# A change to a kernel

A Trainium2 kernel in raw Bass. Each change is traced through the code before it is run; then its result is given, and at the end why.

## The inputs

From the reference program:

~~~python
kernel_name = 'mk_lm_tower_d2_tok_ids512_r4_ac5a49'
~~~

The reference program's inputs, by name, type and shape:

~~~text
x: int32 [64, 128]
L0_tok_emb: float32 [8000, 128]
L0_tok_pos: float32 [1, 1024, 128]
L0_tok_ln1_s: float32 [2, 128]
L0_tok_ln1_b: float32 [2, 128]
L0_tok_Wqk: float32 [2, 128, 128]
L0_tok_Wv: float32 [2, 128, 128]
L0_tok_Wo: float32 [2, 128, 128]
L0_tok_rots: float32 [2, 8, 4, 16, 32]
L0_tok_ln2_s: float32 [2, 128]
L0_tok_ln2_b: float32 [2, 128]
L0_tok_W1: float32 [2, 128, 512]
L0_tok_b1: float32 [2, 512]
L0_tok_W2: float32 [2, 512, 128]
L0_tok_b2: float32 [2, 128]
L0_attn_f_in_proj: float32 [512, 128]
L0_attn_f_conv_w: float32 [256, 1, 2]
L0_attn_f_conv_b: float32 [256]
L0_attn_f_x_proj: float32 [40, 256]
L0_attn_f_dt_w: float32 [256, 8]
L0_attn_f_dt_b: float32 [256]
L0_attn_f_A_log: float32 [256, 16]
L0_attn_f_Dskip: float32 [256]
L0_attn_f_out_proj: float32 [128, 256]
L0_attn_b_in_proj: float32 [512, 128]
L0_attn_b_conv_w: float32 [256, 1, 2]
L0_attn_b_conv_b: float32 [256]
L0_attn_b_x_proj: float32 [40, 256]
L0_attn_b_dt_w: float32 [256, 8]
L0_attn_b_dt_b: float32 [256]
L0_attn_b_A_log: float32 [256, 16]
L0_attn_b_Dskip: float32 [256]
L0_attn_b_out_proj: float32 [128, 256]
L0_attn_ffn_w1: float32 [512, 128]
L0_attn_ffn_b1: float32 [512]
L0_attn_ffn_w2: float32 [128, 512]
L0_attn_ffn_b2: float32 [128]
L0_attn_ln1_g: float32 [128]
L0_attn_ln1_b: float32 [128]
L0_attn_ln2_g: float32 [128]
L0_attn_ln2_b: float32 [128]
L0_ffn_router_w: float32 [128, 8]
L0_ffn_router_b: float32 [8]
L0_ffn_w1: float32 [8, 128, 512]
L0_ffn_b1: float32 [8, 512]
L0_ffn_w2: float32 [8, 512, 128]
L0_ffn_b2: float32 [8, 128]
L1_attn_W_Q: float32 [8, 64, 128]
L1_attn_W_K: float32 [8, 64, 128]
L1_attn_W_V: float32 [8, 64, 128]
L1_attn_W_O: float32 [128, 512]
L1_ffn_and_w1: float32 [160, 160]
L1_ffn_and_b1: float32 [160]
L1_ffn_and_w2: float32 [160, 160]
L1_ffn_and_b2: float32 [160]
L1_ffn_or_w1: float32 [160, 160]
L1_ffn_or_b1: float32 [160]
L1_ffn_or_w2: float32 [160, 160]
L1_ffn_or_b2: float32 [160]
L1_ffn_xor_w1: float32 [160, 160]
L1_ffn_xor_b1: float32 [160]
L1_ffn_xor_w2: float32 [160, 160]
L1_ffn_xor_b2: float32 [160]
~~~

## The kernel

This version passes the check below. Parts that the changes do not touch are left out, as marked.

~~~python
from contextlib import ExitStack
import numpy as np
import concourse.bass as bass
from concourse import mybir
F32 = mybir.dt.float32
BF16 = mybir.dt.bfloat16
I32 = mybir.dt.int32
ALU = mybir.AluOpType
ACT = mybir.ActivationFunctionType
AX_X = mybir.AxisListType.X
NSEQ, L, D = 64, 128, 128
SEQS = 4
T = SEQS * L
NG = NSEQ // SEQS
V = 8000
TH, TDH = 8, 16
DI, DS, DTR = 256, 16, 8
HALVES = DI // 128
NE = 8
FF = 512
NF = FF // 128
AH, ADH = 8, 64
NIB = ((16, 0, 0), (48, 1, 0), (32, 0, 1), (64, 1, 1))
GE, RESULT = 160, 64
OUT_LO, OUT_HI = 80, 96
TINY = 1e-18
ROUND = 12582912.0
END = 1 << 20
BODY_MAIN = 209
TOK0 = 400
TAIL_STEPS = list(range(100, 157)) + list(range(200, 248)) + list(range(300, 325))
TOKEN_STEPS = list(range(TOK0, TOK0 + 72))
DIR, SCAN = 90, 13
WEIGHT = [1.0 for k in range(BODY_MAIN)]
SHARE = [sum(WEIGHT[:k + 1]) / sum(WEIGHT) for k in range(BODY_MAIN)]
BLOB = (
    [("ident", 128), ("mean", 128), ("headsum", 128), ("pos", L),
     ("wqk0", 128), ("wqk1", 128), ("wv0", 128), ("wv1", 128), ("wo0", 128), ("wo1", 128)]
    + [(f"tw1_{l}", FF) for l in range(2)] + [(f"tw2_{l}", FF) for l in range(2)]
    + [(f"{d}in", 2 * DI) for d in "fb"] + [(f"{d}xbc", HALVES * 96) for d in "fb"]
    + [(f"{d}xdt", HALVES * DTR) for d in "fb"] + [(f"{d}dtw", DI) for d in "fb"]
    + [(f"{d}out", HALVES * 128) for d in "fb"] + [(f"{d}alog", HALVES * DS) for d in "fb"]
    + [("mw1", FF), ("mw2", FF)]
    + [("router", NE), ("routerb", NE), ("before", NE * NE), ("ew1", NE * FF), ("ew2", NE * FF)]
    + [("aq", AH * ADH), ("ak", AH * ADH), ("av", AH * ADH), ("ao", 4 * 128), ("keep", 128), ("push", 128)]
    + [("nibval", 64), ("opsel", 64), ("lw1", 3 * 128 + 96), ("lw2", 6 * 128), ("lw2t", 6 * 128)]
)
COLS = (
    ["eps", "one", "tiny", "small", "mask16", "neg16", "c0"]
    + [f"t{n}{l}" for n in ("l1s", "l1b", "l2s", "l2b", "b2") for l in range(2)]
    + [f"tb1_{l}{c}" for l in range(2) for c in range(NF)]
    + [f"{d}{n}{h}" for d in "fb" for n in ("w0", "w1", "cb", "dtb", "dsk") for h in range(HALVES)]
    + [f"mb1_{c}" for c in range(NF)] + ["mb2", "mg1", "mn1", "mg2", "mn2"]
    + [f"eb1_{e}{c}" for e in range(NE) for c in range(NF)] + [f"eb2_{e}" for e in range(NE)]
    + [f"lb1_{o}" for o in range(4)] + [f"lb2_{o}" for o in range(3)] + ["digit"]
)
AT, n = {}, 0
for name, width in BLOB:
    AT[name] = (n, width)
    n += width
NBLOB = n
COL = {name: i for i, name in enumerate(COLS)}
BITS = [("bcast", 2 * DS * 128), ("fieldcum", 128), ("opcode", 128), ("anyop", 128), ("mark", 128)]
BAT, n = {}, 0
for name, width in BITS:
    BAT[name] = (n, width)
    n += width
NBITS = n
def build(nc, ids_d, emb_d, blob_d, cols_d, bits_d, out_d, groups=NG):
    ctx = ExitStack()
    def sb(name, shape, dt=F32):
        return ctx.enter_context(nc.sbuf_tensor(name, shape, dt))
    W = sb("weights", [128, NBLOB])
    COLT = sb("columns", [128, len(COLS)])
    SEL = sb("selections", [128, NBITS], BF16)
    NEGA = sb("neg_a", [128, 2 * HALVES * DS])
    def w(name, rows=128, a=0, n=None, p0=0):
        at, width = AT[name]
        return W[p0:p0 + rows, at + a:at + a + (width if n is None else n)]
    def col(name, rows=128):
        return COLT[0:rows, COL[name]:COL[name] + 1]
    def sel(name, rows=128, a=0, n=128):
        return SEL[0:rows, BAT[name][0] + a:BAT[name][0] + a + n]
    h_next, h_cur = sb("h_next", [128, T]), sb("h_cur", [128, T])
    h1, h1c = sb("h1", [128, T]), sb("h1c", [128, T])
    m_xin, m_xr, m_x1 = sb("m_xin", [128, T]), sb("m_xr", [128, T]), sb("m_x1", [128, T])
    m_xc, m_sq, m_rs = sb("m_xc", [128, T]), sb("m_sq", [128, T]), sb("m_rs", [128, T])
    m_u = sb("m_u", [128, HALVES, T])
    m_g = sb("m_gate", [128, HALVES, T])
    m_dt = sb("m_dt", [128, HALVES, T])
    m_dtu = sb("m_dtu", [128, HALVES, T])
    m_s = [sb(f"m_s{i}", [128, HALVES, T]) for i in range(3)]
    m_e, m_l, m_d = m_s
    hs = m_s[0]
    dbu = [m_s[1], m_s[2]]
    da = sb("decay", [128, 2, HALVES, T])
    hc = sb("h_times_c", [128, 2, HALVES, T])
    bs = sb("b_rows", [128, 2, T])
    bc3 = sb("bc_parts", [96, T], BF16)
    mid = hc[0:96, 0, 0].bitcast(BF16)[:, 0:T]
    dtr = hc[0:DTR, 0, 1]
    side = sb("side", [128, 25, T])
    s_xc, s_sq, s_rs, s_xn = (side[:, i] for i in range(4))
    idx = sb("id_tile", [128, SEQS], I32)
    idxf = sb("ids_f", [128, 2, SEQS])
    idx2 = sb("row_tile", [128, SEQS], I32)
    small = sb("small", [128, 64])
    bank = [ctx.enter_context(nc.psum_tensor(f"bank{i}", [128, T], F32)) for i in range(8)]
    A, B, C = bank[5], bank[6], bank[7]
    class Semaphores(dict):
        def __missing__(self, name):
            self[name] = ctx.enter_context(nc.semaphore(name))
            return self[name]
    s = Semaphores()
    count = {}
    def tick(ins, name):
        count[name] = count.get(name, 0) + 1
        ins.then_inc(s[name], 1)
        return count[name]
    def link(eng, ins, name):
        eng.wait_ge(s[name], tick(ins, name))
    set_up = ExitStack()
    done = {x: set_up.enter_context(nc.semaphore("set_" + x)) for x in ("cols", "bits", "stage", "w", "a", "v0", "v0s", "c0", "nega", "c0s")}
    with nc.Block() as block:
        @block.sync
        def _(sp):
            sp.dma_start(COLT[:, :], cols_d).then_inc(done["cols"], 16)
            stage = m_s[0][:, :, :].rearrange("p a t -> p (a t)")
            for i in range(0, NBITS, 1024):
                k = min(1024, NBITS - i)
                if i:
                    sp.wait_ge(done["bits"], i // 1024)
                sp.dma_start(stage[:, 0:k], bits_d[:, i:i + k]).then_inc(done["stage"], 16)
            sp.dma_start(W[:, :], blob_d).then_inc(done["w"], 16)
        @block.scalar
        def _(act):
            stage = m_s[0][:, :, :].rearrange("p a t -> p (a t)")
            for i in range(0, NBITS, 1024):
                k = min(1024, NBITS - i)
                act.wait_ge(done["stage"], 16 * (i // 1024 + 1))
                nc.scalar.activation(SEL[:, i:i + k], stage[:, 0:k], ACT.Copy).then_inc(done["bits"], 1)
            act.wait_ge(done["w"], 16)
            n = 2 * HALVES * DS
            nc.scalar.activation(NEGA[:, :], W[:, AT["falog"][0]:AT["falog"][0] + n], ACT.Exp).then_inc(done["a"], 1)
        @block.tensor
        def _(pe):
            pe.wait_ge(done["w"], 16)
            pe.wait_ge(done["cols"], 16)
            nc.tensor.matmul(A[:, 0:1], w("wv0"), col("tl1b0"), start=True, stop=True).then_inc(done["v0"], 1)
            pe.wait_ge(done["v0s"], 1)
            nc.tensor.matmul(A[:, 1:2], w("wo0"), small[:, 0:1], start=True, stop=True).then_inc(done["c0"], 1)
        @block.vector
        def _(dve):
            dve.wait_ge(done["a"], 1)
            nc.vector.tensor_scalar(NEGA[:, :], NEGA[:, :], -1.0, None, ALU.mult).then_inc(done["nega"], 1)
            dve.wait_ge(done["v0"], 1)
            nc.vector.tensor_copy(small[:, 0:1], A[:, 0:1]).then_inc(done["v0s"], 1)
            dve.wait_ge(done["c0"], 1)
            nc.vector.tensor_copy(col("c0"), A[:, 1:2]).then_inc(done["c0s"], 1)
    numbers = sorted(x.num for x in done.values())
    nc.vector.sem_clear(range(numbers[0], numbers[-1] + 1))
    nc.all_engine_barrier()
    set_up.close()
    def body(g_token, do_main, do_tail, g_out, do_token):
        count.clear()
        class Steps:
            def __init__(self, parts):
                self.gen = (t for part in parts for t in part)
                self.at = next(self.gen, END)
            def upto(self, t):
                while self.at <= t:
                    self.at = next(self.gen, END)
        def drive(main, token, tail):
            side_steps = (TAIL_STEPS if do_tail else []) + (TOKEN_STEPS if do_token else [])
            q = Steps(([tail()] if do_tail else []) + ([token()] if do_token else []))
            if do_main:
                m = Steps([main()])
                for k in range(BODY_MAIN):
                    m.upto(k)
                    q.upto(side_steps[int(len(side_steps) * SHARE[k]) - 1])
                m.upto(END - 1)
            q.upto(END - 1)
        TQ = 3 if do_tail else 0
        block = nc.Block()
        with block:
            @block.tensor
            def _(pe):
                mm = nc.tensor.matmul
                def ln(p, q, t0, x, ready, bk):
                    yield t0
                    pe.wait_ge(s[ready[0]], ready[1])
                    tick(mm(bk[:, :], w("mean"), x, start=True, stop=True), p + "mean")
                    yield t0 + 3
                    pe.wait_ge(s[p + "sq"], q + 1)
                    tick(mm(bk[:, :], w("mean"), s_sq if p != "m_" else m_sq[:, :], start=True, stop=True), p + "var")
                def ffn(p, q, t0, x, w1, w2, gbuf, hb, yb, ready):
                    for c in range(NF + 1):
                        yield t0 + 2 * c
                        if c == 0:
                            pe.wait_ge(s[ready[0]], ready[1])
                        if c < NF:
                            if c >= 2:
                                pe.wait_ge(s[p + "g"], q * NF + c - 1)
                            tick(mm(hb[c % 2][:, :], w(w1, a=128 * c, n=128), x, start=True, stop=True), p + "h")
                        if c:
                            pe.wait_ge(s[p + "g"], q * NF + c)
                            tick(mm(yb[:, :], w(w2, a=128 * (c - 1), n=128), gbuf[:, (c - 1) % 2],
                                    start=(c == 1), stop=(c == NF)), p + "y")
                def token():
                    emb = side[:, 18]
                    y1, y2 = side[:, 4], side[:, 5]
                    gbuf = side[:, 6:8]
                    yield TOK0 + 2
                    if do_tail:
                        pe.wait_ge(s["f_osb"], 1)
                    for j in range(SEQS):
                        pe.wait_ge(s[f"t_emb{j}"], 16)
                        last = nc.tensor.transpose(A[:, j * L:(j + 1) * L], emb[:, j * D:(j + 1) * D], w("ident"))
                    tick(last, "t_embT")
                    yield from ln("l_", TQ + 0, TOK0 + 4, y1, ("t_y1", 1), A)
                    yield from ffn("t_", 0, TOK0 + 10, s_xn, "tw1_0", "tw2_0", gbuf, (A, B), C, ("l_ln", TQ + 1))
                    yield from ln("l_", TQ + 1, TOK0 + 20, y2, ("t_y2", 1), A)
                    yield TOK0 + 26
                    pe.wait_ge(s["l_ln"], TQ + 2)
                    tick(mm(A[:, :], w("wqk0"), s_xn, start=True, stop=True), "t_q")
                    tick(mm(B[:, :], w("wqk1"), s_xn, start=True, stop=True), "t_q")
                    for j in range(SEQS):
                        last = mm(C[:, j * D:(j + 1) * D], s_xn[:, j * L:(j + 1) * L], w("wv1"), start=True, stop=True)
                    tick(last, "t_v")
                    yield TOK0 + 28
                    for c, bk in enumerate((A, B)):
                        pe.wait_ge(s["t_qsq"], c + 1)
                        tick(mm(bk[:, :], w("headsum"), side[:, 8 + c], start=True, stop=True), "t_n2")
                    qa, ka, E = side[:, 14:16], side[:, 16:18], side[:, 8:10]
                    vaug = side[:, 18:20].rearrange("p a t -> p (a t)")[:, 0:SEQS * TH * 17]\
                        .rearrange("p (j h e) -> p j h e", j=SEQS, h=TH)
                    for it in range(TH + 1):
                        yield TOK0 + 32 + 2 * it
                        if it < TH:
                            c, r = it // 4, slice(32 * (it % 4), 32 * (it % 4) + 32)
                            if it == 0:
                                pe.wait_ge(s["t_ka"], 1)
                            else:
                                pe.wait_ge(s["t_e"], it)
                            for j in range(SEQS):
                                last = mm(A[:, j * L:(j + 1) * L], ka[r, c, j * L:(j + 1) * L],
                                          qa[r, c, j * L:(j + 1) * L], start=True, stop=True)
                            tick(last, "t_s")
                        if it:
                            pe.wait_ge(s["t_e"], it)
                            if it == 1:
                                pe.wait_ge(s["t_va"], 1)
                            for j in range(SEQS):
                                o = C[:, 136 * j + 17 * (it - 1):136 * j + 17 * it] if j < 3 else B[:, 17 * (it - 1):17 * it]
                                last = mm(o, E[:, (it - 1) % 2, j * L:(j + 1) * L], vaug[:, j, it - 1, :],
                                          start=True, stop=True)
                            tick(last, "t_o")
                    yield TOK0 + 51
                    pe.wait_ge(s["t_on"], 1)
                    for j in range(SEQS):
                        last = nc.tensor.transpose(A[:, j * L:(j + 1) * L], side[:, 20, j * D:(j + 1) * D], w("ident"))
                    tick(last, "t_oT")
                    yield TOK0 + 54
                    pe.wait_ge(s["t_oTs"], 1)
                    tick(mm(A[:, :], w("wo1"), side[:, 21], start=True, stop=True), "t_att")
                    yield from ln("l_", TQ + 2, TOK0 + 56, y1, ("t_y1", 2), A)
                    yield from ffn("t_", 1, TOK0 + 62, s_xn, "tw1_1", "tw2_1", gbuf, (A, B), C, ("l_ln", TQ + 3))
                def main():
                    yield from ln("m_", 0, 0, h_cur[:, :], ("m_in", 1), bank[0])
                    for d, dn in enumerate("fb"):
                        t0 = 6 + DIR * d
                        yield t0
                        if d == 0:
                            pe.wait_ge(s["m_ln"], 1)
                        else:
                            pe.wait_ge(s["m_yg"], 1)
                            pe.wait_ge(s["m_hc"], DS)
                            pe.wait_ge(s["m_bs"], DS)
                        for e in range(2 * HALVES):
                            tick(mm(bank[e][:, :], w(dn + "in", a=128 * e, n=128), m_xin[:, :], start=True, stop=True),
                                 "m_xz")
                        yield t0 + 3
                        pe.wait_ge(s["m_u"], 2 * (d + 1))
                        for h in range(HALVES):
                            mm(bank[0][0:96, :], w(dn + "xbc", a=96 * h, n=96), m_u[:, h],
                               start=(h == 0), stop=(h == HALVES - 1))
                        for h in range(HALVES):
                            last = mm(bank[1][0:DTR, :], w(dn + "xdt", a=DTR * h, n=DTR), m_u[:, h],
                                      start=(h == 0), stop=(h == HALVES - 1))
                        tick(last, "m_x")
                        yield t0 + 5
                        pe.wait_ge(s["m_dtr"], d + 1)
                        pe.wait_ge(s["m_gate"], 2 * (d + 1))
                        for h in range(HALVES):
                            tick(mm(bank[2 + h][:, :], w(dn + "dtw", rows=DTR, a=128 * h, n=128), dtr,
                                    start=True, stop=True), "m_dtp")
                        for st in range(DS + 4):
                            n = d * DS + st
                            yield t0 + SCAN + 4 * st
                            if st == 0:
                                pe.wait_ge(s["m_bc"], d + 1)
                                pe.wait_ge(s["m_v"], d + 1)
                            if st < DS:
                                if st:
                                    pe.wait_ge(s["m_bs"], n)
                                tick(mm(bank[2][:, :], sel("bcast", 96, a=128 * st), bc3[:, :], start=True, stop=True),
                                     "m_b")
                            for h in range(HALVES):
                                if 3 <= st < DS + 3:
                                    if h == 0:
                                        pe.wait_ge(s["m_hc"], n - 2)
                                    else:
                                        yield t0 + SCAN + 4 * st + 1
                                    last = mm(bank[h][:, :], w("ident"), hc[:, (st - 3) % 2, h], start=(st == 3),
                                              stop=(st == DS + 2))
                            if 3 <= st < DS + 3:
                                tick(last, "m_y")
                            yield t0 + SCAN + 4 * st + 2
                            if 1 <= st <= DS:
                                if st >= 3:
                                    pe.wait_ge(s["m_hc"], n - 2)
                                tick(mm(bank[3 + (st - 1) % 2][:, :], sel("bcast", 96, a=128 * (DS + st - 1)), bc3[:, :],
                                        start=True, stop=True), "m_c")
                        yield t0 + SCAN + 75
                        pe.wait_ge(s["m_yg"], d + 1)
                        for h in range(HALVES):
                            last = mm(bank[4][:, :], w(dn + "out", a=128 * h, n=128), m_g[:, h],
                                      start=(h == 0), stop=(h == HALVES - 1))
                        tick(last, "m_yo")
                    yield from ln("m_", 1, 186, m_xr[:, :], ("m_xr", 2), bank[0])
                    yield from ffn("mf_", 0, 192, m_x1[:, :], "mw1", "mw2", m_u, (bank[0], bank[1]), bank[2], ("m_ln", 2))
                    yield from ln("m_", 2, 202, m_xr[:, :], ("m_xr", 3), bank[0])
                def tail():
                    h2, h3 = side[:, 4], side[:, 5]
                    yield from ln("l_", 0, 100, h1c[:, :], ("e_in", 1), A)
                    yield 106
                    pe.wait_ge(s["l_ln"], 1)
                    for j in range(SEQS):
                        last = mm(A[:, j * NE:(j + 1) * NE], s_xn[:, j * L:(j + 1) * L], w("router"), start=True, stop=True)
                    tick(last, "e_lg")
                    yield 110
                    pe.wait_ge(s["e_comb"], 1)
                    comb = side[:, 11, 0:SEQS * NE]
                    for j in range(SEQS):
                        last = nc.tensor.transpose(B[0:NE, j * L:(j + 1) * L], comb[:, j * NE:(j + 1) * NE], w("ident"))
                    tick(last, "e_cT")
                    gbuf, cT = side[:, 6:8], side[0:NE, 10]
                    for e in range(NE):
                        yield 112 + e
                        if e == 0:
                            pe.wait_ge(s["e_cTs"], 1)
                        if e >= 2:
                            pe.wait_ge(s["e_cd" if e % 2 else "e_ca"], e // 2)
                        tick(mm((A, C)[e % 2][:, :], w("ident", rows=NE, a=e, n=1).to_broadcast([NE, 128]), cT,
                                start=True, stop=True), "e_cb")
                    for n in range(NE * NF + 2):
                        yield 121 + n
                        if n < NE * NF:
                            if n < 2:
                                pe.wait_ge(s["e_cd" if n % 2 else "e_ca"], 4)
                            else:
                                pe.wait_ge(s["e_g"], n - 1)
                            tick(mm((A, C)[n % 2][:, :], w("ew1", a=128 * n, n=128), s_xn, start=True, stop=True), "e_h")
                        if n >= 2:
                            k = n - 2
                            pe.wait_ge(s["e_g"], k + 1)
                            if k % NF == 0 and k:
                                pe.wait_ge(s["e_t"], k // NF)
                            tick(mm(B[:, :], w("ew2", a=128 * k, n=128), gbuf[:, k % 2],
                                    start=(k % NF == 0), stop=(k % NF == NF - 1)), "e_y")
                    yield from ln("l_", 1, 200, h2, ("e_out", 1), A)
                    q, k, v = side[:, 6:10], side[:, 10:14], side[:, 14:18]
                    for i in range(8):
                        yield 206 + i
                        if i == 0:
                            pe.wait_ge(s["l_ln"], 2)
                        if i >= 2:
                            pe.wait_ge(s["a_ke" if i % 2 else "a_qe"], i // 2)
                        tick(mm((A, B)[i % 2][:, :], w("ak" if i % 2 else "aq", a=128 * (i // 2), n=128), s_xn,
                                start=True, stop=True), "a_qk")
                        if i % 2 == 0:
                            if i:
                                pe.wait_ge(s["a_ve"], i // 2)
                            tick(mm(C[:, :], s_xn[:, i // 2 * L:(i // 2 + 1) * L], w("av"), start=True, stop=True), "a_v")
                    E, ET, zT = (side[:, 19], side[:, 1]), side[:, 20], side[:, 21:25]
                    for i in range(2 * SEQS + 2):
                        yield 216 + 3 * i
                        j, c = i // 2, i % 2
                        if i == 0:
                            pe.wait_ge(s["a_qe"], 4)
                            pe.wait_ge(s["a_ke"], 4)
                        if i < 2 * SEQS:
                            if i:
                                pe.wait_ge(s["a_m"], i)
                            r = slice(64 * c, 64 * c + 64)
                            for pr in range(4):
                                last = mm(A[:, pr * L:(pr + 1) * L], q[r, pr, j * L:(j + 1) * L],
                                          k[r, pr, j * L:(j + 1) * L], start=True, stop=True)
                            tick(last, "a_s")
                        if i >= 2:
                            jj, cc = (i - 2) // 2, (i - 2) % 2
                            pe.wait_ge(s["a_et"], i - 1)
                            if i == 2:
                                pe.wait_ge(s["a_ve"], 4)
                            if cc == 0 and jj:
                                pe.wait_ge(s["a_zc"], jj)
                            for h in range(4):
                                hh = 2 * h + cc
                                last = mm(C[64 * cc:64 * cc + 64, h * L:(h + 1) * L],
                                          v[:, jj, hh * ADH:(hh + 1) * ADH], ET[:, h * L:(h + 1) * L],
                                          start=True, stop=True)
                            tick(last, "a_z")
                        yield 217 + 3 * i
                        if 1 <= i <= 2 * SEQS:
                            pe.wait_ge(s["a_en"], i)
                            if i >= 2:
                                pe.wait_ge(s["a_et"], i - 1)
                            for h in range(4):
                                last = nc.tensor.transpose(B[:, h * L:(h + 1) * L],
                                                           E[(i - 1) % 2][:, h * L:(h + 1) * L], w("ident"))
                            tick(last, "a_T")
                    yield 246
                    pe.wait_ge(s["a_zc"], SEQS)
                    for pr in range(4):
                        last = mm(A[:, :], w("ao", a=128 * pr, n=128), zT[:, pr], start=(pr == 0), stop=(pr == 3))
                    tick(last, "a_o")
                    yield from ln("l_", 2, 300, h3, ("a_out", 1), A)
                    bits = side[:, 22].bitcast(BF16)
                    yield 307
                    pe.wait_ge(s["f_b"], 2)
                    tick(mm(A[:, :], sel("fieldcum"), bits[:, 0:T], start=True, stop=True), "f_cnt")
                    tick(mm(B[:, :], sel("opcode"), bits[:, 0:T], start=True, stop=True), "f_cnt")
                    mm(C[:, :], sel("mark"), bits[:, T:2 * T], start=True, stop=False)
                    tick(mm(C[:, :], sel("anyop"), bits[:, 0:T], start=False, stop=True), "f_cnt")
                    yield 309
                    pe.wait_ge(s["f_mask"], 4)
                    mm(A[0:64, :], w("nibval"), side[:, 14], start=True, stop=False)
                    tick(mm(A[0:64, :], w("opsel"), s_xn, start=False, stop=True), "f_xg")
                    xg = side[:, 18]
                    for i in range(8):
                        yield 311 + i
                        r, o = i // 4, i % 4
                        if i == 0:
                            pe.wait_ge(s["f_xgs"], 1)
                        if i >= 2:
                            pe.wait_ge(s["f_rd" if i % 2 else "f_ra"], i // 2)
                        m = 128 if o < 3 else 96
                        tick(mm((B, C)[i % 2][0:m, :], w("lw1", rows=32, a=128 * o, n=m, p0=32 * r),
                                xg[32 * r:32 * r + 32], start=True, stop=True), "f_h")
                    yield 320
                    pe.wait_ge(s["f_ra"], 4)
                    pe.wait_ge(s["f_rd"], 4)
                    for o, bk in enumerate((A, B, C)):
                        for r in range(2):
                            mm(bk[:, :], w("lw2", a=128 * (2 * o + r), n=128), side[:, 6 + 4 * r + o],
                               start=(r == 0), stop=False)
                            last = mm(bk[:, :], w("lw2t", rows=96, a=128 * (2 * o + r), n=128),
                                      side[0:96, 6 + 4 * r + 3], start=False, stop=(r == 1))
                        tick(last, "f_y")
                    yield 323
                    pe.wait_ge(s["f_out"], 1)
                    for j in range(SEQS):
                        last = nc.tensor.transpose(A[:, j * D:(j + 1) * D], side[:, 14, j * L:(j + 1) * L], w("ident"))
                    tick(last, "f_oT")
                drive(main, token, tail)
            @block.scalar
            def _(act):
                held = [None]
                def af(out, in_, func, **more):
                    if func in (ACT.Exp, ACT.Ln):
                        if held[0] != "exp":
                            act.preload_act_table_set("natural_log_exp_and_others")
                        held[0] = "exp"
                    elif func in (ACT.Gelu, ACT.Gelu_apprx_tanh, ACT.Silu):
                        held[0] = func
                    return nc.scalar.activation(out, in_, func, **more)
                def ln(p, q, t0, bk, xc, sq, rs):
                    yield t0 + 2
                    act.wait_ge(s[p + "xc"], q + 1)
                    tick(af(sq, xc, ACT.Square), p + "sq")
                    yield t0 + 4
                    act.wait_ge(s[p + "var"], q + 1)
                    link(act, af(rs, bk[:, :], ACT.Ln, bias=col("eps")), p + "lnv")
                    tick(af(rs, rs, ACT.Exp, scale=-0.5), p + "rstd")
                def ffn(p, q, t0, func, b1, gbuf, hb):
                    for c in range(NF):
                        yield t0 + 2 * c + 1
                        act.wait_ge(s[p + "h"], q * NF + c + 1)
                        if c >= 2:
                            act.wait_ge(s[p + "y"], q * NF + c - 1)
                        tick(af(gbuf[:, c % 2], hb[c % 2][:, :], func, bias=col(b1 + str(c))), p + "g")
                def token():
                    gbuf = side[:, 6:8]
                    lnb = (A, s_xc, s_sq, s_rs)
                    yield from ln("l_", TQ + 0, TOK0 + 4, *lnb)
                    yield from ffn("t_", 0, TOK0 + 10, ACT.Gelu_apprx_tanh, "tb1_0", gbuf, (A, B))
                    yield from ln("l_", TQ + 1, TOK0 + 20, *lnb)
                    yield TOK0 + 27
                    for c, bk in enumerate((A, B)):
                        act.wait_ge(s["t_q"], c + 1)
                        tick(af(side[:, 6 + c], bk[:, :], ACT.Copy), "t_qs")
                        tick(af(side[:, 8 + c], bk[:, :], ACT.Square), "t_qsq")
                    yield TOK0 + 30
                    act.wait_ge(s["t_n2c"], 2)
                    r = side[:, 12:14]
                    link(act, af(r, side[:, 10:12], ACT.Ln), "t_nrm")
                    link(act, af(r, r, ACT.Exp, scale=0.5), "t_nrm")
                    link(act, af(r, r, ACT.Ln, bias=col("small")), "t_nrm")
                    tick(af(r, r, ACT.Exp, scale=-1.0), "t_r")
                    E = side[:, 8:10]
                    for it in range(TH):
                        yield TOK0 + 33 + 2 * it
                        act.wait_ge(s["t_s"], it + 1)
                        if it >= 2:
                            act.wait_ge(s["t_o"], it - 1)
                        if it == 0:
                            act.wait_ge(s["t_ka"], 1)
                        tick(af(E[:, it % 2], A[:, :], ACT.Exp, scale=0.25), "t_e")
                    yield TOK0 + 52
                    act.wait_ge(s["t_oT"], 1)
                    tick(af(side[:, 21], A[:, :], ACT.Copy), "t_oTs")
                    yield from ln("l_", TQ + 2, TOK0 + 56, *lnb)
                    yield from ffn("t_", 1, TOK0 + 62, ACT.Gelu_apprx_tanh, "tb1_1", gbuf, (A, B))
                def main():
                    lnb = (bank[0], m_xc[:, :], m_sq[:, :], m_rs[:, :])
                    yield from ln("m_", 0, 0, *lnb)
                    for d, dn in enumerate("fb"):
                        t0 = 6 + DIR * d
                        yield t0 + 1
                        for h in range(HALVES):
                            act.wait_ge(s["m_xz"], 4 * d + 3 + h)
                            if d:
                                act.wait_ge(s["m_yo"], d)
                            tick(af(m_g[:, h], bank[2 + h][:, :], ACT.Silu), "m_gate")
                        yield t0 + 2
                        for h in range(HALVES):
                            act.wait_ge(s["m_cv"], 2 * d + h + 1)
                            tick(af(m_u[:, h], m_l[:, h], ACT.Silu), "m_u")
                        yield t0 + 4
                        act.wait_ge(s["m_x"], d + 1)
                        if d:
                            act.wait_ge(s["m_c"], DS * d)
                        tick(af(dtr, bank[1][0:DTR, :], ACT.Copy), "m_dtr")
                        tick(af(bc3[:, :], bank[0][0:96, :], ACT.Copy), "m_b1")
                        yield t0 + 6
                        act.wait_ge(s["m_r1"], d + 1)
                        tick(af(mid, m_xc[0:96, :], ACT.Copy), "m_mid")
                        yield t0 + 7
                        act.wait_ge(s["m_v"], d + 1)
                        link(act, af(m_e[:, :, :], m_dt[:, :, :], ACT.Abs), "m_sp")
                        link(act, af(m_e[:, :, :], m_e[:, :, :], ACT.Exp, scale=-1.0), "m_ex")
                        tick(af(m_d[:, :, :], m_e[:, :, :], ACT.Identity, scale=-0.5, bias=col("one")), "m_lo")
                        tick(af(m_l[:, :, :], m_e[:, :, :], ACT.Ln, bias=col("one")), "m_l1")
                        lo = 1 - d
                        for st in range(DS):
                            n = d * DS + st
                            yield t0 + SCAN + 4 * st + 2
                            act.wait_ge(s["m_b"], n + 1)
                            if n >= 2:
                                act.wait_ge(s["m_dbu"], n - 1)
                            tick(af(bs[:, st % 2], bank[2][:, :], ACT.Copy), "m_bs")
                            if st == 0:
                                act.wait_ge(s["m_dtu"], d + 1)
                            for h in range(HALVES):
                                yield t0 + SCAN + 4 * st + 3 + h
                                if h == 0 and st >= 2:
                                    act.wait_ge(s["m_scan"], n - 1)
                                a = (2 * d + h) * DS + st
                                o = da[:, st % 2, h].rearrange("p (j t) -> p j t", j=SEQS)
                                i = m_dt[:, h].rearrange("p (j t) -> p j t", j=SEQS)
                                last = af(o[:, :, lo:lo + L - 1], i[:, :, lo:lo + L - 1], ACT.Exp,
                                          scale=NEGA[:, a:a + 1])
                            tick(last, "m_da")
                    yield from ln("m_", 1, 186, *lnb)
                    yield from ffn("mf_", 0, 192, ACT.Gelu, "mb1_", m_u, (bank[0], bank[1]))
                    yield from ln("m_", 2, 202, *lnb)
# ... lines 577 to 640 left out
            def _(dve):
                tt, ts, stt = nc.vector.tensor_tensor, nc.vector.tensor_scalar, nc.vector.scalar_tensor_tensor
                def ln(p, q, t0, bk, x, xc, rs, out, g=None, b=None):
                    yield t0 + 1
                    dve.wait_ge(s[p + "mean"], q + 1)
                    tick(tt(xc, x, bk[:, :], ALU.subtract), p + "xc")
                    yield t0 + 5
                    dve.wait_ge(s[p + "rstd"], q + 1)
                    if g is None:
                        link(dve, tt(out, xc, rs, ALU.mult), p + "ln")
                    else:
                        link(dve, tt(out, xc, rs, ALU.mult), p + "lnm")
                        link(dve, ts(out, out, col(g), col(b), ALU.mult, ALU.add), p + "ln")
                def token():
                    y1, y2 = side[:, 4], side[:, 5]
                    yield TOK0
                    dve.wait_ge(s["t_ids"], 16)
                    link(dve, ts(idxf[:, 0], idx[:, :], float(-V), float(V - 1), ALU.max, ALU.min), "t_ix")
                    link(dve, ts(idxf[:, 1], idxf[:, 0], 0.0, float(V), ALU.is_lt, ALU.mult), "t_ix")
                    link(dve, tt(idx2[:, :], idxf[:, 0], idxf[:, 1], ALU.add), "t_rows")
                    yield TOK0 + 3
                    dve.wait_ge(s["t_embT"], 1)
                    pos = w("pos").rearrange("p (a t) -> p a t", a=1).to_broadcast([128, SEQS, L])
                    link(dve, stt(y1.rearrange("p (j t) -> p j t", j=SEQS), A[:, :].rearrange("p (j t) -> p j t", j=SEQS),
                                  col("c0"), pos, ALU.add, ALU.add), "t_y1")
                    lnb = (s_xc, s_rs, s_xn)
                    yield from ln("l_", TQ + 0, TOK0 + 4, A, y1, *lnb, "tl2s0", "tl2b0")
                    yield TOK0 + 19
                    dve.wait_ge(s["t_y"], NF)
                    link(dve, ts(y2, C[:, :], col("tb20"), None, ALU.add), "t_y2")
                    yield from ln("l_", TQ + 1, TOK0 + 20, A, y2, *lnb, "tl1s1", "tl1b1")
                    yield TOK0 + 27
                    vaug = side[:, 18:20].rearrange("p a t -> p (a t)")[:, 0:SEQS * TH * 17]\
                        .rearrange("p (j h e) -> p j h e", j=SEQS, h=TH)
                    dve.wait_ge(s["t_v"], 1)
                    nc.vector.memset(vaug[:, :, :, 16:17], 1.0)
                    for j in range(SEQS):
                        last = nc.vector.tensor_copy(vaug[:, j, :, 0:16],
                                                     C[:, j * D:(j + 1) * D].rearrange("p (h e) -> p h e", h=TH))
                    tick(last, "t_va")
                    yield TOK0 + 29
                    for c, bk in enumerate((A, B)):
                        dve.wait_ge(s["t_n2"], c + 1)
                        tick(ts(side[:, 10 + c], bk[:, :], TINY, None, ALU.max), "t_n2c")
                    yield TOK0 + 31
                    dve.wait_ge(s["t_r"], 1)
                    dve.wait_ge(s["t_qs"], 2)
                    q, n2, r, tmp, qa, ka = (side[:, a:a + 2] for a in (6, 10, 12, 8, 14, 16))
                    link(dve, tt(tmp, n2, r, ALU.mult), "t_kq")
                    link(dve, tt(ka, q, r, ALU.mult), "t_kq")
                    link(dve, stt(qa, tmp, col("mask16"), q, ALU.mult, ALU.add), "t_kq")
                    link(dve, ts(ka, ka, col("neg16"), None, ALU.add), "t_ka")
                    yield TOK0 + 50
                    dve.wait_ge(s["t_o"], TH)
                    on = side[:, 20].rearrange("p (j h e) -> p j h e", j=SEQS, h=TH)
                    rc = small[:, 32:64].rearrange("p (j h e) -> p j h e", j=SEQS, e=1)
                    for j in range(SEQS):
                        o = (C[:, 136 * j:136 * j + 136] if j < 3 else B[:, 0:136]).rearrange("p (h e) -> p h e", h=TH)
                        link(dve, nc.vector.reciprocal(rc[:, j], o[:, :, 16:17]), "t_rc")
                        last = tt(on[:, j], o[:, :, 0:16], rc[:, j].to_broadcast([128, TH, 16]), ALU.mult)
                    tick(last, "t_on")
                    yield TOK0 + 55
                    dve.wait_ge(s["t_att"], 1)
                    link(dve, tt(y1, A[:, :], y1, ALU.add), "t_y1")
                    yield from ln("l_", TQ + 2, TOK0 + 56, A, y1, *lnb, "tl2s1", "tl2b1")
                    yield TOK0 + 71
                    dve.wait_ge(s["t_y"], 2 * NF)
                    link(dve, stt(y2, C[:, :], col("tb21"), y2, ALU.add, ALU.add), "t_y2")
                    link(dve, tt(y2, y1, y2, ALU.add), "t_y2")
                    tick(ts(h_next[:, :], y2, 0.5, None, ALU.mult), "t_out")
                def main():
                    lnb = (m_xc[:, :], m_rs[:, :])
                    yield from ln("m_", 0, 0, bank[0], h_cur[:, :], *lnb, m_xin[:, :])
                    for d, dn in enumerate("fb"):
# ... lines 715 to 749 left out
                        flat = lambda x: x.rearrange("p h t -> p (h t)")[:, ::step]
                        for st in range(DS):
                            yield t0 + SCAN + 4 * st + 8
                            n = d * DS + st
                            dve.wait_ge(s["m_da"], n + 1)
                            dve.wait_ge(s["m_dbu"], n + 1)
                            if n:
                                dve.wait_ge(s["m_hc"], n)
                            tick(nc.vector.tensor_tensor_scan(flat(hs[:, :, :]), flat(da[:, st % 2]),
                                                              flat(dbu[st % 2][:, :, :]), 0.0, ALU.mult, ALU.add),
                                 "m_scan")
                            yield t0 + SCAN + 4 * st + 10
                            dve.wait_ge(s["m_scan"], n + 1)
                            dve.wait_ge(s["m_c"], n + 1)
# ... lines 764 to 766 left out
                            tick(tt(hc[:, st % 2], hs[:, :, :], cb, ALU.mult), "m_hc")
                        yield t0 + SCAN + 74
                        dve.wait_ge(s["m_y"], DS * (d + 1))
                        for h in range(HALVES):
                            last = stt(m_dtu[:, h], m_u[:, h], col(f"{dn}dsk{h}"), bank[h][:, :], ALU.mult, ALU.add)
                        link(dve, last, "m_ys")
                        link(dve, tt(m_g[:, :, :], m_dtu[:, :, :], m_g[:, :, :], ALU.mult), "m_yg")
                        yield t0 + SCAN + 76
                        dve.wait_ge(s["m_yo"], d + 1)
                        link(dve, tt(m_xr[:, :], bank[4][:, :], (m_xr if d else m_xin)[:, :], ALU.add), "m_xr")
# ... lines 777 to 905 left out
            def _(pool):
                def token():
                    yield TOK0 + 1
                    pool.wait_ge(s["t_rows"], 1)
                    if do_tail:
                        pool.wait_ge(s["f_h"], 8)
                    for j in range(SEQS):
                        pool.indirect_dma_start(
                            out=side[:, 18, j * D:(j + 1) * D], out_offset=None, in_=emb_d,
                            in_offset=bass.IndirectOffsetOnAxis(ap=idx2[:, j:j + 1], axis=0)).then_inc(s[f"t_emb{j}"], 16)
                    yield END - 1
                    for j in range(SEQS):
                        pool.wait_ge(s[f"t_emb{j}"], 16)
                    for j in range(SEQS):
                        pool.dma_reset(range(s[f"t_emb{j}"].num, s[f"t_emb{j}"].num + 1))
                def main():
                    for d in range(2):
                        t0 = 6 + DIR * d
                        yield t0 + 9
                        pool.wait_ge(s["m_lo"], d + 1)
                        tick(nc.gpsimd.tensor_tensor(m_d[:, :, :], m_d[:, :, :], m_e[:, :, :], ALU.mult), "m_low")
                        for st in range(DS):
                            yield t0 + SCAN + 4 * st + 4
                            n = d * DS + st
                            if st == 0:
                                pool.wait_ge(s["m_dtu"], d + 1)
                            pool.wait_ge(s["m_bs"], n + 1)
                            if st >= 2:
                                pool.wait_ge(s["m_scan"], n - 1)
                            b = bs[:, st % 2].rearrange("p (a t) -> p a t", a=1).to_broadcast([128, HALVES, T])
                            tick(nc.gpsimd.tensor_tensor(dbu[st % 2][:, :, :], m_dtu[:, :, :], b, ALU.mult), "m_dbu")
                def tail():
                    return iter(())
                drive(main, token, tail)
            @block.sync
            def _(sp):
                if do_token:
                    sp.dma_start(idx[:, :], ids_d[:, bass.ds(g_token * SEQS, SEQS)]).then_inc(s["t_ids"], 16)
                if do_tail:
                    sp.wait_ge(s["f_osb"], 1)
                    sp.dma_start(out_d[bass.ds(g_out * SEQS, SEQS)].rearrange("j t d -> t j d"),
                                 side[:, 23].rearrange("p (j d) -> p j d", j=SEQS)).then_inc(s["f_done"], 16)
                    sp.wait_ge(s["f_done"], 16)
# ... lines 949 to 959 left out
def lay_out(x):
    blob = np.zeros((128, NBLOB), np.float32)
    cols = np.zeros((128, len(COLS)), np.float32)
    bits = np.zeros((128, NBITS), np.float32)
    def put(name, a, p0=0, at=0):
        a = a.reshape(a.shape[0], -1)
        blob[p0:p0 + a.shape[0], AT[name][0] + at:AT[name][0] + at + a.shape[1]] = a
    def chunks(a):
        return a.reshape(-1, 128, a.shape[1]).transpose(1, 0, 2).reshape(128, -1)
    def c(name, a):
        cols[0:np.size(a), COL[name]] = a
# ... lines 971 to 974 left out
    for h in range(TH):
        put(f"wqk{h // 4}", x["L0_tok_Wqk"][1][:, h * TDH:(h + 1) * TDH], at=32 * (h % 4))
    for l in range(2):
        put(f"wv{l}", x["L0_tok_Wv"][l])
# ... lines 979 to 992 left out
    for d in "fb":
# ... lines 994 to 999 left out
        for h in range(HALVES):
            r = slice(128 * h, 128 * h + 128)
            put(d + "xdt", xp[r, 0:DTR], at=DTR * h)
            for k in range(3):
                put(d + "xbc", xp[r, DTR:DTR + 2 * DS], at=96 * h + 32 * k)
            c(f"{d}w0{h}", x[p + "conv_w"][r, 0, 0])
            c(f"{d}w1{h}", x[p + "conv_w"][r, 0, 1])
# ... lines 1007 to 1018 left out
    for e in range(NE):
        put("ew1", x["L0_ffn_w1"][e], at=FF * e)
        put("ew2", chunks(x["L0_ffn_w2"][e]), at=FF * e)
        c(f"eb2_{e}", x["L0_ffn_b2"][e])
        for i in range(NF):
# ... lines 1024 to 1040 left out
    for o, op in enumerate(("and", "or", "xor")):
        p = f"L1_ffn_{op}_"
        w1, w2, b1, b2 = x[p + "w1"], x[p + "w2"][:, RESULT:RESULT + 1], x[p + "b1"], x[p + "b2"]
        for r in range(2):
            for i, feature in enumerate((0, 1, 44, 45, 46)):
                put("lw1", w1[feature:feature + 1, 0:128], p0=32 * r + i, at=128 * o)
                put("lw1", w1[feature:feature + 1, 128:GE], p0=32 * r + i, at=3 * 128 + 32 * o)
            first = (OUT_LO, OUT_HI)[r]
            put("lw2", np.repeat(w2[0:128], 16, axis=1), at=128 * (2 * o + r) + first)
            put("lw2t", np.repeat(w2[128:GE], 16, axis=1), p0=32 * o, at=128 * (2 * o + r) + first)
        c(f"lb1_{o}", b1[0:128])
        cols[32 * o:32 * o + 32, COL["lb1_3"]] = b1[128:GE]
# ... lines 1053 to 1055 left out
    c("digit", digit)
    def bit(name, a, at=0):
        bits[0:a.shape[0], BAT[name][0] + at:BAT[name][0] + at + a.shape[1]] = a
    for i in range(2 * DS):
        m = np.zeros((96, 128))
        m[[i, 32 + i, 64 + i]] = 1.0
        bit("bcast", m, at=128 * i)
    bit("fieldcum", cum)
    m = np.zeros((128, 128))
# ... lines 1065 to 1073 left out
def kernel(**inputs):
# ... lines 1075 to 1081 left out
    args = [nc.dram_tensor(k, a.shape, mybir.dt.from_np(a.dtype), kind="ExternalInput").ap() for k, a in arrays.items()]
    out = nc.dram_tensor("out", (NSEQ, L, D), F32, kind="ExternalOutput").ap()
# ... lines 1084 to 1087 left out
~~~

## The check

Each version is built for the chip and then run in the instruction-level simulator with its race detector on. The run must end, and the outputs must be finite and agree with the reference within bounds. A version can fail by a data race, a semaphore race, a deadlock, NaN or inf, wrong values, a read of memory that it has not written, or a refusal by the build. The simulator fills memory that was never written with NaN and refuses most reads of bytes that still belong to an earlier tile.

## Change 1, to the kernel above

~~~diff
--- before.py
+++ after.py
@@ -177,7 +177,9 @@
                 m = Steps([main()])
                 for k in range(BODY_MAIN):
                     m.upto(k)
-                    q.upto(side_steps[int(len(side_steps) * SHARE[k]) - 1])
+                    share = int(len(side_steps) * SHARE[k])
+                    if share:
+                        q.upto(side_steps[share - 1])
                 m.upto(END - 1)
             q.upto(END - 1)
         TQ = 3 if do_tail else 0
~~~

### Trace

1. There is one hunk, in `drive`. The index expression `side_steps[int(len(side_steps) * SHARE[k]) - 1]` becomes `share`, with `q.upto(side_steps[share - 1])` run only if `share` is non-zero. No operand, shape, buffer, bank, semaphore count or wait is edited. What can move is the emission order of `main` against the side stream (`tail`, then `token`) on every engine that calls `drive`.

2. The old order. The tail list has 57 + 48 + 25 = 130 steps and the token list has 72, so both together make 202. At k=0, `int(202/209)` is 0 and the old index is -1, the last entry, 471. `q.upto(471)` therefore emitted all of tail and token right after main step 0, leaving only the pool's `yield END - 1`. Token alone, `int(72/209)` = 0, and tail alone, `int(130/209)` = 0, behave alike. So the old code ran the side stream as one block, and the change introduces real interleaving.

3. The new order by hand, 202 steps. k=0: share 0, nothing. k=1: `int(404/209)` = 1, side step 100. k=104: `int(202*105/209)` = 101, entry 100, which is step 243. k=136: `int(202*137/209)` = 132, entry 131, step 401. k=208: share 202, step 471. `SHARE[208]` is exactly 209/209, and `q.upto(END - 1)` drains the rest anyway. With token alone, k=0 and k=1 give 0 and k=2 gives 1. An empty list gives share 0 and is no longer indexed.

4. Can the interleaving deadlock? All engines cut both streams at the same k, so the emission is one common order of blocks. A cycle needs a wait whose producer sits in a later step of its own stream on another engine. The step numbers decide this.

5. Main scan, relative to t0+SCAN. PE at 4st waits `m_bs` n, made by ScalarE at 4(st-1)+2. ScalarE at 4st+2 waits `m_dbu` n-1, made by Pool at 4(st-2)+4. Pool at 4st+4 waits `m_bs` n+1 (4st+2) and `m_scan` n-1 (4st). VectorE at 4st+8 waits `m_da` and `m_dbu`, both from 4st+4. VectorE at 4st+10 waits `m_c` n+1, made by PE at 4(st+1)+2 = 4st+6. PE at 4st waits `m_hc` n-2, made at 4(st-3)+10 = 4st-2. Last trip: `m_y` is ticked at 73, VectorE reads at 74, PE follows at 75, VectorE at 76. Direction two starts at 90, after 13+76 = 89. Every printed producer is earlier.

6. Token. VectorE 400 makes `t_rows`, Pool 401 gathers, PE 402 transposes, VectorE 403 makes `t_y1`, PE 404 uses it. In the ffn, PE at 410+2c waits `t_g` c, made by ScalarE at 409+2c; `t_y` 4 is at 418 and VectorE reads at 419. In attention, PE at 432+2it waits `t_e` it, made at 431+2it; VectorE 450, PE 451, ScalarE 452, PE 454, VectorE 455 follow. All monotone.

7. Tail into token: Pool at 401 waits `f_h` 8, ticked by PE at 318; PE at 402 waits `f_osb`, a tail signal. Tail stays ahead of token in `q`. Printed PE tail steps rise: 112+e, 121+n up to 154, 206+i, 217+3i up to 244, 246, 300 on. The ScalarE and VectorE tail bodies and part of VectorE main are left out, so their step numbers are not established.

8. Does any memory lose an ordering it got from the block order? Main uses `bank[0]` to `bank[4]`, `m_*`, `da`, `hc` (with `mid` and `dtr`), `bs`, `bc3`, `h_cur` and `h1`; the side stream uses A, B, C (banks 5 to 7), `side`, `small`, `s_*`, `idx`, `idxf`, `idx2`, `h1c` and `h_next`. These are disjoint. The Trainium skill's PSUM page puts collisions at bank × quadrant, and neither stream enters the other's banks. `h_next` is written only by token in the printed code; the copy to `h_cur` is left out.

9. Semaphore counts: names differ by stream (`m_`, `mf_` against `l_`, `t_`, `e_`, `a_`, `f_`). The shared `l_` counts stay in tail-then-token order via `TQ`. No count moves.

10. ScalarE tables: Silu from main can now fall between the side stream's Exp calls. `af` keeps `held` in emission order, sets it to Silu, and the next Exp or Ln meets `if held[0] != "exp"` and preloads. The Trainium skill's ScalarE page warns that a missing function gives wrong results, and says that a pass of the compiler back end puts a load before every activation that needs one. The cost is extra table loads.

11. Weighing: no fault was found. The riskiest item is the new cross-engine interleaving, closed by the shared `q.upto(side_steps[share - 1])` cut and the monotone steps of 5 to 7. The remaining risk is a deadlock from an unprinted step number. The forecast is a pass.

Verdict before the run: it passes the check (chance of passing: 90 in 100).

### Result

The version deadlocked.

~~~text
DeadlockException: Deadlock detected!
simulate(): machine quiescent with 7 timeline(s) still parked — deadlock:
  Core 0: PE waits for DVE, DVE waits for PE.
  The program has branches, so an instruction said to be still to come may never run.
  Core 0: PE is stuck at I-2289 (EventSemaphore, just before kernel.py:421): a_en (Sem217) is 5 and must be >= 6. DVE I-3536 (TensorTensor, kernel.py:851) adds 1 on each pass of its loop, and DVE is stuck in that loop at I-3638; 23 more instructions would add to it.
  Core 0: DVE is stuck at I-3638 (TensorTensor, kernel.py:778): m_yo (Sem170) is 0 and must be >= 1. PE I-2296 (Matmult, kernel.py:329) would add 1, but comes 6 instructions after I-2289, where PE is stuck; 3 more instructions would add to it.
  Core 0: SP is stuck at I-7011 (FusedRegOps, just before kernel.py:948): f_osb (Sem235) is 0 and must be >= 1. ACT I-3110 (Activation, kernel.py:478) would add 1, but comes 70 instructions after I-3007, where ACT is stuck; 2 more instructions would add to it.
  Core 0: ACT is stuck at I-3007 (EventSemaphore, just before kernel.py:478): m_xz (Sem156) is 4 and must be >= 7. PE I-1885 (Matmult, kernel.py:282) adds 1 on each pass of its loop, and PE is stuck in that loop at I-2289; 15 more instructions would add to it.
  Core 0: PL is stuck at I-4034 (TensorTensor, kernel.py:928): m_lo (Sem184) is 1 and must be >= 2. ACT I-2722 (Activation, kernel.py:478) adds 1 on each pass of its loop, and ACT is stuck in that loop at I-3007; 3 more instructions would add to it.
~~~

## Trying a fix

VectorE waits for `m_yo` 1 and PE for `a_en` 6. PE runs `for st in range(DS + 4)`, so st runs to 19. That trip issues nothing, but yields t0+SCAN+76 and +78, main steps 95 and 97. The following `yield t0 + SCAN + 75` is 94, yet its matmuls are emitted only at k=97. VectorE emits the `m_yo` wait at 95. At k=96 `int(202*97/209)` is 93, entry 92, step 235: PE's `a_en` 6 wait, ahead of `m_yo`. VectorE's sixth `a_en` tick comes behind its own `m_yo` wait. The added `if share:` exposes this by spreading the side stream, formerly emitted after main step 0. A repair must put `m_yo` before that cut; dropping the empty trip does so without moving other work.

~~~diff
--- before.py
+++ after.py
@@ -297,5 +297,5 @@
                             tick(mm(bank[2 + h][:, :], w(dn + "dtw", rows=DTR, a=128 * h, n=128), dtr,
                                     start=True, stop=True), "m_dtp")
-                        for st in range(DS + 4):
+                        for st in range(DS + 3):
                             n = d * DS + st
                             yield t0 + SCAN + 4 * st
~~~

The last scan trip is now st=18, with steps 72, 73 and 74, so PE emits `m_yo` at main step 94 before VectorE waits at 95. `stop` still fires at `DS + 2`, `m_c` ends at st=16, and every count stays the same. Direction two likewise rises to 184 before the normalisation at 186. The other printed step lists rise. Left-out tail and VectorE steps could hide another inversion, but a pass is more likely. Chance of passing: 82 in 100.

The patched version passed the check.

The pass in the simulator, with no run on a chip, confirms the cure: the idle trip issued nothing, and the side stream stays spread over `main`. The patch does move other work, against what was said before the run: on PE the first block of direction two goes from main step 97 to 96, and the first block of the normalisation after it from 187 to 186. Nor must a repair move `m_yo`: placing VectorE's wait for it behind the sixth `a_en` tick would also break this cycle. It shows that no left-out step number deadlocks in the runs made, not that every left-out list rises. `Steps.upto` still accepts a falling step number without complaint.

## Why change 1 failed

`while self.at <= t` holds a block back until every larger number yielded before it has been passed. A block's place is therefore the largest number that its generator has yielded so far. Before the change, the cut at index -1 put no printed side step between main steps 1 and 208, so the late place did no harm. A chip would hang too: the Trainium skill's page on debugging hangs names unsatisfiable semaphore waits as a cause.

The trace in hindsight. The forecast was wrong. Step 5 failed at its last trip: "VectorE reads at 74, PE follows at 75". It took the number in `yield t0 + SCAN + 75` as the place of emission, without checking that PE's generator reaches it in rising order. Relative to t0+SCAN, the failing version yields 72, 73, 74, 76, 78, then 75.

"Direction two starts at 90, after 13+76 = 89" fails for the same reason: PE's previous place is 13+78 = 91, past 90. Step 4's rule compared step numbers where it needed the running maximum of each generator.

Step 11 then called the steps monotone and left the risk to an unprinted number; the deciding yields are printed. Step 2's account of index -1 and step 3's arithmetic hold. The same calculation at k = 95 to 97 would have shown side steps falling between the wait and its producer.

To carry over. When a change starts interleaving generator streams cut by step number, run each generator's yields through the last trip, idle trips included, and place each block at the largest number yielded so far before comparing waits with their producers.
